# A change to a kernel

A Trainium2 kernel in raw Bass. Each change is traced through the code before it is run; then its result is given, and at the end why.

## The inputs

From the reference program:

~~~python
kernel_name = 'mk_gnn_preln_d2_gnn_r8_71c7cb'
~~~

The reference program's inputs, by name, type and shape:

~~~text
x: float32 [1024, 512]
src: int32 [16384]
dst: int32 [16384]
L0_gnn_Wq: float32 [512, 512]
L0_gnn_bq: float32 [512]
L0_gnn_Wk: float32 [512, 512]
L0_gnn_bk: float32 [512]
L0_gnn_Wv: float32 [512, 512]
L0_gnn_bv: float32 [512]
L1_gnn_W1: float32 [512, 512]
L1_gnn_b1: float32 [512]
L1_gnn_gamma: float32 [512]
L1_gnn_beta: float32 [512]
L1_gnn_W2: float32 [512, 512]
L1_gnn_b2: float32 [512]
~~~

## The kernel

This version passes the check below. Parts that the changes do not touch are left out, as marked.

~~~python
from contextlib import ExitStack
import concourse.bass as bass
from concourse import mybir
P = 128
N = 1024
D = 512
E = 16384
NT = N // P
KC = D // P
NCH = E // P
HALF = 512
WIN = 64
NW = N // WIN
UNROLL = 2
RING = 8
ORDER = (14, 15) + tuple(range(14))
ITEM_BANKS = 4
LOADS = 2
XT = 4
EXACT = 4096.0
SCALE = float(D) ** -0.5
NEG = -1.0e6
EPS = 1e-5
ALU = mybir.AluOpType
ACT = mybir.ActivationFunctionType
AX = mybir.AxisListType
F32 = mybir.dt.float32
F32R = mybir.dt.float32r
BF16 = mybir.dt.bfloat16
F16 = mybir.dt.float16
I32 = mybir.dt.int32
I16 = mybir.dt.int16
U8 = mybir.dt.uint8
def gnn_kernel(nc, x, src, dst, Wq, bq, Wk, bk, Wv, bv, W1, b1, gamma, beta, W2, b2, out):
    ctx = ExitStack()
    def sb(name, shape, dt, where=ctx):
        return where.enter_context(nc.sbuf_tensor(name, shape, dt))
    def shared(*groups):
        made = []
        for g in groups:
            s = ExitStack()
            made += [sb(name, shape, dt, s) for name, shape, dt in g]
            s.close()
        return made
    def hold(name, kib):
        sb(name, [P, 256 * kib], F32)
    hT, pT, w2, _, w2_raw, g32 = shared(
        [("hT", [P, 2, KC, N], F32R)],
        [("pT", [P, 2, 2, NT, P], F32R), ("w2", [P, 2, KC, D], F32R)],
        [("pT_place", [P, 2, 2, NT, P], F32R), ("w2_raw", [P, 2, KC, D], F32)],
        [("g32", [P, KC, N], F32)])
    hold("region_hT", 32)
    wA, wA_raw, x1 = shared([("wA", [P, 2, KC, D], F32R)],
                            [("wA_raw", [P, 2, KC, D], F32)],
                            [("x1", [P, NT, D], F32)])
    hold("region_wA", 16)
    wB, wB_raw = shared([("wB", [P, 2, KC, D], F32R)], [("wB_raw", [P, 2, KC, D], F32)])
    hold("region_wB", 16)
    qh, _, src_oh, edge_i, edge_f, chunk1, hit, reach = shared(
        [("qh", [P, NT, 2, KC * P], F32R)],
        [("qh_first_half", [P, NT // 2, 2, KC * P], F32R), ("src_oh", [P, RING, UNROLL, HALF], BF16)],
        [("edge_i", [P, 2, P], I32), ("edge_f", [P, 2, P], F32), ("chunk1", [P, 2, NCH], F32),
         ("hit", [P, 2, NCH], F32), ("reach", [P, 2, NCH], F32)])
    hold("region_qh", 32)
    kT, cnt = shared([("kT", [P, 2, KC, N], F32R)], [("cnt", [P, NT, N], F32R)])
    hold("region_kT", 32)
    v, zT = shared([("v", [P, NT, 2, D], F32R)], [("zT", [P, 2, KC, N], F32R)])
    hold("region_v", 32)
    T = sb("T", [P, 2, N], F32)
    cnt16 = sb("cnt16", [P, NT, N], I16)
    adj = sb("adj", [P, NT, N], U8)
    xt = sb("xt", [P, XT, D], F32)
    ht, iota = shared([("ht", [P, D], F32)], [("iota", [P, HALF], F16)])
    hold("region_ht", 2)
    vb, iota_w = shared([("vb", [P, 2, D], F32)], [("iota_w", [P, NW, 2 * WIN], F16)])
    hold("region_vb", 4)
    dst_oh = sb("dst_oh", [P, RING, UNROLL, P], BF16)
    ecol = sb("ecol", [P, 2, NCH + UNROLL], F32)
    hnT, res, res_h, adjT = shared(
        [("hnT", [P, 2, KC * P], F32R)],
        [("res", [P, HALF], F32R), ("res_h", [P, 2, P], F32R)],
        [("adjT", [P, 2, N], BF16)])
    hold("region_hnT", 4)
    bias_row = sb("bias_row", [P, 2, D], F32)
    ident = sb("ident", [P, P], F32)
    identb = sb("identb", [P, P], BF16)
    zerob = sb("zerob", [P, P], BF16)
# ... lines 88 to 90 left out
    ext = sb("ext", [P, 2], F32)
    lim = sb("lim", [P, 5], F32)
    lohi = sb("lohi", [1, NW], I32)
    bnst1 = sb("bnst1", [P, NT, 6], F32)
    bnag1 = sb("bnag1", [P, NT, 2], F32)
# ... lines 96 to 101 left out
    smx = sb("smx", [P, 4, NT], F32)
    bnst = sb("bnst", [P, 2, 6], F32)
    bnag = sb("bnag", [P, NT, 2], F32)
    lnb = sb("lnb", [P, 3, NT], F32)
    bnc = sb("bnc", [P, 4, KC], F32)
    ps = ctx.enter_context(nc.psum_tensor("ps", [P, 8, HALF], F32))
    bank = lambda b: ps[:, b, :]
    sem_names = """
    ident_zeroed ident_ready zeros_ready pad_ready iota_ready tables_ready consts
    dst_in src_in ext_ready ext_ps edge_f_ready ecol_ps ecol_ready lim_ready lim_ps bounds_ready
    x_in0 x_in1 x_in2 x_in3 bk_in bcol_in bias_in b1_in
    wA_in0 wA_in1 wB_in0 wB_in1 w2_in0 w2_in1 w_hi w_lo wp_lo
    bn1_ready ln_coef h_ready item_ps item_hi item_lo hT_half_used
    onehots onehots_used c_done c16 adjT_ready loops_added adj_ps adj_evac
    deg_ready degm_ready degm_ps flag_ready dinv_ready
    s_ps mask_set masked top_ready exp_done rinv_ready pT_ps p_hi p_lo pv_ps xb_ready x1_ready
    bn_ready ln2_coef h2_ready h2T_ps h2T_hi h2T_lo w1_ps h1_tmp h1_hi h1_lo
    cnt_act cnt_dve bc_ps bc_ready agg1_ps g_ready g_stats z_coef z_ready z_hi z_lo
    w2_ps h2b_tmp h2b_hi h2b_lo agg2_ps out_ready out_done0 out_done1 out_done2 out_done3
    res_ready res_used pool_step dve_step
    """.split()
    S = {n: ctx.enter_context(nc.semaphore(n)) for n in sem_names}
    first_items = [("h", t, 0) for t in range(KC)]
    behind = [[] for _ in range(NW)]
    behind[0] = [("k", 0, c) for c in range(KC)]
    behind[1] = [("v", 0, 0), ("h", 4, 0), ("v", 1, 0), ("h", 5, 0)]
    behind[2] = [("v", 2, 0), ("h", 6, 0), ("v", 3, 0), ("h", 7, 0)]
    behind[3] = [("k", 1, 0), ("k", 1, 1)]
    behind[4] = [("k", 1, 2)]
    behind[5] = [("k", 1, 3)]
    behind[6] = [("v", 4, 0)]
    behind[7] = [("v", 5, 0)]
    behind[8] = [("v", 6, 0)]
    behind[9] = [("v", 7, 0)]
    behind[11] = [("q", 0, 0)]
    behind[12] = [("q", 0, 1)]
    behind[13] = [("q", 0, 2)]
    behind[14] = [("q", 0, 3)]
    items = first_items + sum(behind, []) + [("q", 1, c) for c in range(KC)]
    nth = lambda item: items.index(item) + 1
    item_bank = lambda item: 4 + items.index(item) % ITEM_BANKS
    adj_bank = lambda i: 2 + i % 2
    block_of = lambda i: ORDER[2 * i] // 2
    def item_dest(item, part):
        what, n, c = item
        if what == "h":
            return hT[:, part, :, n * P:(n + 1) * P]
        if what == "k":
            return kT[:, part, c, n * HALF:(n + 1) * HALF]
        if what == "q":
            return qh[:, 4 * n:4 * n + 4, part, c * P:(c + 1) * P]
        return v[:, n, part, :]
    def item_ps(item):
        ps_ = bank(item_bank(item))
        if item[0] == "h":
            return ps_.rearrange("p (k n) -> p k n", k=KC)
        return ps_.rearrange("p (t n) -> p t n", t=4) if item[0] == "q" else ps_
    weights = [(Wk, wA, wA_raw, "wA_in", 16), (Wv, wB, wB_raw, "wB_in", 16), (Wq, wA, wA_raw, "wA_in", 32),
               (W1, wB, wB_raw, "wB_in", 32), (W2, w2, w2_raw, "w2_in", 16)]
    def weight_load(i, j, what):
        k = KC // LOADS
        w, raw = weights[i][1:3]
        at, part = {"hi": (w, 0), "lo": (w, 1), "raw": (raw, 1)}[what]
        return at[:, part, j * k:(j + 1) * k, :]
    ACT_COUNTS, DVE_COUNTS = (0, 1, 2, 3), (4, 5, 6, 7)
    block = ctx.enter_context(nc.Block())
    @block.sync
    def _(sp):
        sp.dma_start(edge_i[:, 0, :], dst.rearrange("(c j) -> c j", j=P)).then_inc(S["dst_in"], 16)
        sp.dma_start(edge_i[:, 1, :], src.rearrange("(c j) -> c j", j=P)).then_inc(S["src_in"], 16)
        def load_x(n):
            if XT <= n < NT + XT:
                sp.wait_ge(S["h_ready"], n - XT + 1)
            if n >= NT + XT:
                sp.wait_ge(S["x1_ready"], n - NT - XT + 1)
            sp.dma_start(xt[:, n % XT, :], x[(n % NT) * P:(n % NT + 1) * P, :]).then_inc(S[f"x_in{n % XT}"], 16)
        def load_w(i):
            k = KC // LOADS
            for j in range(LOADS):
                sp.dma_start(weight_load(i, j, "raw"), weights[i][0].rearrange("(k p) n -> p k n", p=P)[
                    :, j * k:(j + 1) * k, :]).then_inc(S[f"{weights[i][3]}{j}"], 16)
# ... lines 183 to 185 left out
        sp.dma_start(bcol[:, 1, :], bk.rearrange("(c p) -> p c", p=P),
                     allow_slow_non_contiguous=True).then_inc(S["bk_in"], 16)
        load_w(1)
        for i, b in ((0, bq), (2, gamma), (3, beta)):
            sp.dma_start(bcol[:, i, :], b.rearrange("(c p) -> p c", p=P),
                         allow_slow_non_contiguous=True).then_inc(S["bcol_in"], 16)
        for t in range(XT, NT):
            load_x(t)
        sp.dma_start(bias_row[:, 0, :], bv.rearrange("(o n) -> o n", o=1).to_broadcast([P, D])).then_inc(S["bias_in"], 16)
        sp.dma_start(bias_row[:, 1, :], b1.rearrange("(o n) -> o n", o=1).to_broadcast([P, D])).then_inc(S["b1_in"], 16)
        for t in range(XT):
            load_x(NT + t)
# ... lines 198 to 200 left out
        load_w(3)
        sp.wait_ge(S["item_ps"], len(items))
        load_w(4)
        for t in range(XT, NT):
            load_x(NT + t)
        sp.wait_ge(S["xb_ready"], NT)
        sp.dma_start(bias_row[:, 0, :], b2.rearrange("(o n) -> o n", o=1).to_broadcast([P, D])).then_inc(S["bias_in"], 16)
        for t in range(NT):
            sp.wait_ge(S["out_ready"], t + 1)
            sp.dma_start(out[t * P:(t + 1) * P, :], xt[:, t % XT, :]).then_inc(S[f"out_done{t % XT}"], 16)
        for u in range(XT):
            sp.wait_ge(S[f"out_done{u}"], 16 * NT // XT)
    @block.gpsimd
    def _(pool):
        def pw(out_, in_, w):
            return pool.tensor_tensor(out_, in_, half_pow[:, 0:w], ALU.pow)
        pool.memset(ident[:, :], 0.0).then_inc(S["ident_zeroed"], 1)
        pool.iota(iota_w[:, :, :].rearrange("p w (a d) -> p w a d", a=2), pattern=[[WIN, NW], [N, 2], [1, WIN]], base=0,
                  channel_multiplier=0, allow_small_or_imprecise_dtypes=True)
        pool.iota(win0[:, 0:1], pattern=[[0, 1]], base=0, channel_multiplier=WIN,
                  allow_small_or_imprecise_dtypes=True)
        pool.iota(win0[:, 1:2], pattern=[[0, 1]], base=WIN - 1, channel_multiplier=WIN,
                  allow_small_or_imprecise_dtypes=True)
        pool.iota(chunk1[:, 0, :], pattern=[[1, NCH]], base=1, channel_multiplier=0,
                  allow_small_or_imprecise_dtypes=True)
        pool.iota(chunk1[:, 1, :], pattern=[[-1, NCH]], base=NCH, channel_multiplier=0,
                  allow_small_or_imprecise_dtypes=True).then_inc(S["tables_ready"], 1)
        pool.memset(zerob[:, :], 0.0).then_inc(S["zeros_ready"], 1)
        pool.wait_ge(S["ident_zeroed"], 1)
        pool.affine_select(out=ident[:, :], in_=ident[:, :], compare_op=ALU.not_equal, fill=1.0, base=0,
                           pattern=[[-1, P]], channel_multiplier=1).then_inc(S["ident_ready"], 1)
        pool.iota(iota[:, :], pattern=[[1, HALF]], base=0, channel_multiplier=0,
                  allow_small_or_imprecise_dtypes=True).then_inc(S["iota_ready"], 1)
        pool.memset(half_pow[:, :], -0.5)
        pool.wait_ge(S["ident_ready"], 1)
        pool.tensor_copy(identb[:, :], ident[:, :]).then_inc(S["consts"], 1)
        n_steps = [0]
        def step(ins):
            n_steps[0] += 1
            ins.then_inc(S["pool_step"], 1)
            pool.wait_ge(S["pool_step"], n_steps[0])
        def ln1(t):
            p = slice(t, t + 2)
            pool.wait_ge(S["bn1_ready"], t + 2)
            pool.tensor_scalar(lnc[:, 0, p], bnag1[:, p, 0], -1.0, 0.0, ALU.mult, ALU.add)
            step(pool.tensor_scalar(lnc[:, 1, p], bnag1[:, p, 1], 1.0, EPS, ALU.mult, ALU.add))
            step(pw(lnc[:, 2, p], lnc[:, 1, p], 2))
            pool.tensor_tensor(lnc[:, 3, p], lnc[:, 0, p], lnc[:, 2, p], ALU.mult).then_inc(S["ln_coef"], 2)
        def split_w(i, loads=range(LOADS)):
            for j in loads:
                pool.wait_ge(S["w_hi"], i * LOADS + j + 1)
                pool.tensor_tensor(weight_load(i, j, "lo"), weight_load(i, j, "raw"), weight_load(i, j, "hi").bitcast(F32),
                                   ALU.subtract).then_inc(S["wp_lo"], 1)
# ... lines 254 to 257 left out
        def add_bv(t):
            n = NT + t
            if t == 0:
                pool.wait_ge(S["bias_in"], 16)
            pool.wait_ge(S[f"x_in{n % XT}"], 16 * (n // XT + 1))
            pool.tensor_tensor(xt[:, n % XT, :], xt[:, n % XT, :], bias_row[:, 0, :], ALU.add).then_inc(S["xb_ready"], 1)
        def mask_fill(t):
            if t >= 2:
                pool.wait_ge(S["pT_ps"], t - 1)
            pool.memset(T[:, t % 2, :], NEG / SCALE).then_inc(S["mask_set"], 1)
        def ln2_coef(t):
            pool.wait_ge(S["bn_ready"], t + 1)
            step(pool.tensor_scalar(lnb[:, 0, t:t + 1], bnag[:, t, 1:2], 1.0, EPS, ALU.mult, ALU.add))
            step(pw(lnb[:, 1, t:t + 1], lnb[:, 0, t:t + 1], 1))
            pool.tensor_scalar(lnb[:, 2, t:t + 1], bnag[:, t, 0:1], lnb[:, 1, t:t + 1], -1.0, ALU.mult,
                               ALU.mult).then_inc(S["ln2_coef"], 1)
# ... lines 274 to 297 left out
    def _(act):
        def split_w(i, loads=range(LOADS)):
            for j in loads:
                act.wait_ge(S[f"{weights[i][3]}{j}"], weights[i][4])
                act.activation(weight_load(i, j, "hi"), weight_load(i, j, "raw"),
                               ACT.Copy).then_inc(S["w_hi"], 1)
        def layer_norm(t):
            act.wait_ge(S["ln_coef"], t + 1)
            if t >= KC:
                act.wait_ge(S["item_ps"], nth(("h", t - KC, 0)))
            act.activation(T[:, (t % KC) // 2, (t % 2) * D:(t % 2 + 1) * D], xt[:, t % XT, :], ACT.Relu,
                           bias=lnc[:, 3, t:t + 1], scale=lnc[:, 2, t:t + 1]).then_inc(S["h_ready"], 1)
        def counts(i):
            w = ORDER[i]
            rows = slice(w % 2 * WIN, (w % 2 + 1) * WIN)
            act.wait_ge(S["c_done"], i + 1)
            for a in range(2):
                act.activation(cnt16[rows, w // 2, a * HALF:(a + 1) * HALF], ps[a * WIN:(a + 1) * WIN, i % 2, :], ACT.Copy,
                               accum_out=degp[rows, a, w // 2:w // 2 + 1]).then_inc(S["c16"], 1)
        def adj_out(i):
            act.wait_ge(S["adj_ps"], i + 1)
            act.activation(adj[:, :, block_of(i) * P:(block_of(i) + 1) * P],
                           bank(adj_bank(i)).bitcast(BF16).rearrange("p (s n) -> p s n", s=NT),
                           ACT.Copy).then_inc(S["adj_evac"], 1)
        def hi_of(item):
            what, n, c = item
            act.wait_ge(S["item_ps"], nth(item))
            if what in "kq":
                if item == ("q", 1, 0):
                    act.wait_ge(S["c_done"], NW)
                act.activation(item_dest(item, 0), item_ps(item), ACT.Identity,
                               bias=bcol[:, "qk".index(what), c:c + 1]).then_inc(S["item_hi"], 1)
            else:
                act.activation(item_dest(item, 0), item_ps(item), ACT.Copy).then_inc(S["item_hi"], 1)
        layer_norm(0)
        layer_norm(1)
        split_w(0, (0,))
        layer_norm(2)
        layer_norm(3)
        hi_of(("h", 0, 0))
        hi_of(("h", 1, 0))
        split_w(0, (1,))
        hi_of(("h", 2, 0))
        hi_of(("h", 3, 0))
        act.wait_ge(S["bk_in"], 16)
        for i in range(NW):
            counts(i)
            if i == 1:
                split_w(1)
            if i < 2:
                layer_norm(KC + 2 * i)
                layer_norm(KC + 2 * i + 1)
            if i >= 4 and i % 2 == 0:
                adj_out(i // 2 - 2)
            if i == 10:
                split_w(2)
                act.wait_ge(S["bcol_in"], 48)
            for item in behind[i]:
                hi_of(item)
        adj_out(NT - 2)
        adj_out(NT - 1)
        hi_of(("q", 1, 0))
        def softmax_exp(t):
            act.wait_ge(S["top_ready"], t + 1)
            act.activation(T[:, t % 2, :], T[:, t % 2, :], ACT.Exp, bias=smx[:, 1, t:t + 1], scale=SCALE,
                           accum_out=smx[:, 2, t:t + 1]).then_inc(S["exp_done"], 1)
        def p_hi(t):
            act.wait_ge(S["pT_ps"], t + 1)
            if t >= 2:
                act.wait_ge(S["pv_ps"], t - 1)
            act.activation(pT[:, t % 2, 0, :, :], ps[:, 4:6, :].rearrange("p a (k n) -> p (a k) n", n=P),
                           ACT.Copy).then_inc(S["p_hi"], 1)
        def h2_relu(t):
            act.wait_ge(S["ln2_coef"], t + 1)
            if t >= 1:
                act.wait_ge(S["h2T_ps"], t)
            act.activation(ht[:, :], x1[:, t, :], ACT.Relu, bias=lnb[:, 2, t:t + 1],
                           scale=lnb[:, 1, t:t + 1]).then_inc(S["h2_ready"], 1)
        def h2T_hi(t):
            act.wait_ge(S["h2T_ps"], t + 1)
            if t >= 1:
                act.wait_ge(S["w1_ps"], t)
            act.activation(hnT[:, 0, :], bank(7), ACT.Copy).then_inc(S["h2T_hi"], 1)
        def h1_hi(t):
            act.wait_ge(S["h1_tmp"], t + 1)
            act.activation(qh[:, t, 0, :], vb[:, t % 2, :], ACT.Copy, scale=dinv[:, t:t + 1]).then_inc(S["h1_hi"], 1)
        def count_parts(blocks):
            for b in blocks:
                act.activation(cnt[:, b, :], cnt16[:, b, :], ACT.Copy).then_inc(S["cnt_act"], 1)
        act.wait_ge(S["dinv_ready"], 1)
        for i in range(NT + 2):
# ... lines 389 to 410 left out
            if 0 <= i - 3 < LOADS:
                split_w(4, (i - 3,))
            if i == NT - 1:
                act.wait_ge(S["s_ps"], NT)
# ... lines 415 to 422 left out
        for t in range(NT):
            act.wait_ge(S["h2b_tmp"], t + 1)
            act.activation(qh[:, t, 0, :], vb[:, t % 2, :], ACT.Copy, scale=dinv[:, t:t + 1]).then_inc(S["h2b_hi"], 1)
    @block.vector
    def _(dve):
        n_steps = [0]
        def step(ins):
            n_steps[0] += 1
            ins.then_inc(S["dve_step"], 1)
            dve.wait_ge(S["dve_step"], n_steps[0])
        dve.memset(ecol[:, :, NCH:], -1.0).then_inc(S["pad_ready"], 1)
        dve.wait_ge(S["dst_in"], 16)
        dve.tensor_reduce(ext[:, 0:1], edge_i[:, 0, :], AX.X, ALU.min)
        dve.tensor_reduce(ext[:, 1:2], edge_i[:, 0, :], AX.X, ALU.max).then_inc(S["ext_ready"], 1)
        dve.wait_ge(S["src_in"], 16)
        step(dve.tensor_scalar(edge_f[:, 1, :], edge_i[:, 1, :], float(HALF), float(N), ALU.is_ge, ALU.mult))
        step(dve.tensor_tensor(edge_f[:, 0, :], edge_f[:, 1, :], edge_i[:, 0, :], ALU.add))
        dve.scalar_tensor_tensor(out=edge_f[:, 1, :], in0=edge_f[:, 1, :], scalar=-0.5, in1=edge_i[:, 1, :], op0=ALU.mult,
                                 op1=ALU.add).then_inc(S["edge_f_ready"], 1)
        def stats(t):
            for u in (t, t + 1):
                dve.wait_ge(S[f"x_in{u % XT}"], 16 * (u // XT + 1))
                ins = dve.bn_stats(bnst1[:, u, :], xt[:, u % XT, :])
            step(ins)
            for u in (t, t + 1):
                dve.bn_aggr(bnag1[:, u, :], bnst1[:, u:u + 1, :]).then_inc(S["bn1_ready"], 1)
        stats(0)
        dve.wait_ge(S["tables_ready"], 1)
        dve.wait_ge(S["ext_ps"], 1)
        low, high = (bank(1)[:, a * P:(a + 1) * P] for a in range(2))
        step(dve.tensor_scalar(hit[:, 0, :], low, win0[:, 1:2], None, ALU.is_le))
        step(dve.scalar_tensor_tensor(out=hit[:, 1, :], in0=high, scalar=win0[:, 0:1], in1=hit[:, 0, :], op0=ALU.is_ge,
                                      op1=ALU.mult))
        step(dve.tensor_tensor(reach[:, :, :], hit[:, 1:2, :].to_broadcast([P, 2, NCH]), chunk1[:, :, :], ALU.mult))
        step(dve.tensor_reduce(lim[:, 0:2], reach[:, :, :], AX.X, ALU.max))
        step(dve.tensor_scalar(lim[:, 2:3], lim[:, 1:2], 1.0, -1.0, ALU.max, ALU.mult))
        step(dve.scalar_tensor_tensor(out=lim[:, 3:4], in0=lim[:, 2:3], scalar=float(NCH + 1), in1=lim[:, 0:1], op0=ALU.add,
                                      op1=ALU.max))
        dve.scalar_tensor_tensor(out=lim[:, 4:5], in0=lim[:, 3:4], scalar=256.0, in1=lim[:, 2:3], op0=ALU.mult,
                                 op1=ALU.add).then_inc(S["lim_ready"], 1)
        stats(2)
        dve.wait_ge(S["ecol_ps"], 1)
        dve.tensor_copy(ecol[:, :, 0:NCH], bank(3)[:, 0:2 * P].rearrange("p (a n) -> p a n", a=2)).then_inc(S["ecol_ready"], 1)
        dve.wait_ge(S["lim_ps"], 1)
        dve.tensor_scalar(lohi[0:1, :], bank(2)[0:1, 0:NW], float(NCH), None, ALU.add).then_inc(S["bounds_ready"], 1)
        dve.wait_ge(S["bounds_ready"], 1)
        dve.wait_ge(S["ecol_ready"], 1)
        def adj_cols(i):
            dve.wait_ge(S["c16"], 4 * (i + 1))
            if i >= 2:
                dve.wait_ge(S["adj_ps"], i - 1)
            b = block_of(i)
            dve.tensor_scalar(adjT[:, i % 2, :], cnt16[:, b, :], 1.0, None, ALU.min).then_inc(S["adjT_ready"], 1)
            dve.wait_ge(S["adjT_ready"], i + 1)
            dve.tensor_tensor(cnt16[:, b, b * P:(b + 1) * P], cnt16[:, b, b * P:(b + 1) * P], identb[:, :],
                              ALU.add).then_inc(S["loops_added"], 1)
        def split_w(i, j):
            dve.wait_ge(S["w_hi"], i * LOADS + j + 1)
            dve.tensor_tensor(weight_load(i, j, "lo"), weight_load(i, j, "raw"),
                              weight_load(i, j, "hi").bitcast(F32), ALU.subtract).then_inc(S["w_lo"], 1)
        def lo_of(item):
            what, n, c = item
            dve.wait_ge(S["item_hi"], nth(item))
            hi = item_dest(item, 0).bitcast(F32)
            if what in "kq":
                dve.scalar_tensor_tensor(out=item_dest(item, 1), in0=item_ps(item),
                                         scalar=bcol[:, "qk".index(what), c:c + 1], in1=hi, op0=ALU.add,
                                         op1=ALU.subtract).then_inc(S["item_lo"], 1)
            else:
                dve.tensor_tensor(item_dest(item, 1), item_ps(item), hi, ALU.subtract).then_inc(S["item_lo"], 1)
        made = dve.alloc_register("made")
        dve.reg_mov(made, 0)
        dve.wait_ge(S["pad_ready"], 1)
        dve.wait_ge(S["iota_ready"], 1)
        dve.wait_ge(S["consts"], 1)
        def onehots(i):
            w = ORDER[i]
            bounds = dve.value_load(lohi[0:1, w:w + 1], min_val=256, max_val=257 * NCH)
            first, end = bounds & 255, bounds >> 8
            with dve.Fori(first, end, UNROLL) as c:
                k = dve.snap(made, min_val=0, max_val=NW * NCH // UNROLL)
                slot = k & (RING - 1)
                dve.wait_ge(S["onehots_used"], k + 1)
                for j in range(UNROLL):
                    dve.tensor_scalar(src_oh[:, bass.ds(slot, 1), j, :].rearrange("p a n -> p (a n)"), iota[:, :],
                                      ecol[:, 1, bass.ds(c + j, 1)], None, ALU.is_equal)
                for j in range(UNROLL):
                    made_one = dve.tensor_scalar(dst_oh[:, bass.ds(slot, 1), j, :].rearrange("p a n -> p (a n)"),
                                                 iota_w[:, w, :], ecol[:, 0, bass.ds(c + j, 1)], None, ALU.is_equal)
                made_one.then_inc(S["onehots"], 1)
                dve.reg_add(made, made, 1)
        for i in range(NW):
            if i >= 2:
                for item in behind[i - 2]:
                    lo_of(item)
            if i == 2:
                split_w(1, 0)
                split_w(1, 1)
            onehots(i)
            if i == 0:
                split_w(0, 0)
                lo_of(("h", 0, 0))
                lo_of(("h", 1, 0))
                split_w(0, 1)
                lo_of(("h", 2, 0))
                lo_of(("h", 3, 0))
                dve.wait_ge(S["bk_in"], 16)
            if i < 2:
                stats(KC + 2 * i)
            if i >= 3 and i % 2 == 1:
                adj_cols((i - 3) // 2)
            if i == 11:
                split_w(2, 0)
                split_w(2, 1)
                dve.wait_ge(S["bcol_in"], 48)
        for i in range(NW - 2, NW):
            for item in behind[i]:
                lo_of(item)
        adj_cols(NT - 1)
        step(dve.scalar_tensor_tensor(out=deg[:, :], in0=degp[:, 0, :], scalar=1.0, in1=degp[:, 1, :], op0=ALU.add,
                                      op1=ALU.add))
        dve.tensor_reduce(degm[:, 0:1], deg[:, :], AX.X, ALU.max).then_inc(S["degm_ready"], 1)
        dve.sem_inc(S["deg_ready"], 1)
        lo_of(("q", 1, 0))
        def large_flag():
            dve.wait_ge(S["degm_ps"], 1)
            step(dve.tensor_reduce(degm[0:1, 1:2], bank(6)[0:1, 0:P], AX.X, ALU.max))
            step(dve.tensor_scalar(degm[0:1, 2:3], degm[0:1, 1:2], EXACT, None, ALU.is_gt))
            dve.tensor_copy(flag[0:1, 0:1], degm[0:1, 2:3]).then_inc(S["flag_ready"], 1)
        def mask_and_max(t):
            dve.wait_ge(S["mask_set"], t + 1)
            dve.wait_ge(S["s_ps"], t + 1)
            dve.copy_predicated(T[:, t % 2, :], adj[:, t, :],
                                ps[:, 2 * (t % 2):2 * (t % 2) + 2, :].rearrange("p a n -> p (a n)")
                                ).then_inc(S["masked"], 1)
            dve.wait_ge(S["masked"], t + 1)
            step(dve.tensor_reduce(smx[:, 0, t:t + 1], T[:, t % 2, :], AX.X, ALU.max))
            dve.tensor_scalar(smx[:, 1, t:t + 1], smx[:, 0, t:t + 1], -SCALE, None, ALU.mult).then_inc(S["top_ready"], 1)
        def p_lo(t):
            dve.wait_ge(S["p_hi"], t + 1)
            dve.tensor_tensor(pT[:, t % 2, 1, :, :], ps[:, 4:6, :].rearrange("p a (k n) -> p (a k) n", n=P),
                              pT[:, t % 2, 0, :, :].bitcast(F32), ALU.subtract).then_inc(S["p_lo"], 1)
            dve.wait_ge(S["exp_done"], t + 1)
            dve.reciprocal(smx[:, 3, t:t + 1], smx[:, 2, t:t + 1]).then_inc(S["rinv_ready"], 1)
        def residual(t):
            n = NT + t
            dve.wait_ge(S["xb_ready"], t + 1)
            dve.wait_ge(S["rinv_ready"], t + 1)
            dve.wait_ge(S["pv_ps"], t + 1)
            dve.scalar_tensor_tensor(out=x1[:, t, :], in0=bank(6), scalar=smx[:, 3, t:t + 1], in1=xt[:, n % XT, :],
                                     op0=ALU.mult, op1=ALU.add).then_inc(S["x1_ready"], 1)
            dve.wait_ge(S["x1_ready"], t + 1)
            step(dve.bn_stats(bnst[:, 0, :], x1[:, t, :]))
            dve.bn_aggr(bnag[:, t, :], bnst[:, 0:1, :]).then_inc(S["bn_ready"], 1)
            dve.wait_ge(S["bn_ready"], t + 1)
        def h2T_lo(t):
            dve.wait_ge(S["h2T_hi"], t + 1)
            dve.tensor_tensor(hnT[:, 1, :], bank(7), hnT[:, 0, :].bitcast(F32), ALU.subtract).then_inc(S["h2T_lo"], 1)
        def h1_out(t):
            dve.wait_ge(S["w1_ps"], t + 1)
            dve.tensor_tensor(vb[:, t % 2, :], bank(7), bias_row[:, 1, :], ALU.add).then_inc(S["h1_tmp"], 1)
            dve.wait_ge(S["h1_hi"], t + 1)
            dve.scalar_tensor_tensor(out=qh[:, t, 1, :], in0=vb[:, t % 2, :], scalar=dinv[:, t:t + 1],
                                     in1=qh[:, t, 0, :].bitcast(F32), op0=ALU.mult,
                                     op1=ALU.subtract).then_inc(S["h1_lo"], 1)
# ... lines 588 to 610 left out
        def z_lo(c):
            dve.wait_ge(S["z_hi"], c + 1)
            dve.tensor_tensor(zT[:, 1, c, :], g32[:, c, :], zT[:, 0, c, :].bitcast(F32),
                              ALU.subtract).then_inc(S["z_lo"], 1)
        dve.wait_ge(S["flag_ready"], 1)
        large = dve.value_load(flag[0:1, 0:1], min_val=0, max_val=1)
        def rest_of_counts(g, cols, h_cols=None):
            with dve.If(large > 0):
                with dve.Fori(0, NT) as d:
                    dve.wait_ge(S["res_used"], d + g * NT + 1)
                    w = cols.stop - cols.start
                    if h_cols:
                        dve.tensor_copy(res_h[:, :, :], qh[:, bass.ds(d, 1), :, h_cols].rearrange(
                            "p t a n -> p (t a) n").bitcast(F32))
                    dve.tensor_tensor(res[:, 0:w], cnt16[:, bass.ds(d, 1), cols].rearrange("p t n -> p (t n)"),
                                      cnt[:, bass.ds(d, 1), cols].rearrange("p t n -> p (t n)").bitcast(F32),
                                      ALU.subtract).then_inc(S["res_ready"], 1)
# ... lines 628 to 644 left out
        for t in range(NT + 1):
            if t < NT:
                dve.wait_ge(S["w2_ps"], t + 1)
                if t >= 2:
                    dve.wait_ge(S["h2b_lo"], t - 1)
                dve.tensor_tensor(vb[:, t % 2, :], bank(t), bias_row[:, 0, :], ALU.add).then_inc(S["h2b_tmp"], 1)
            if t >= 1:
                u = t - 1
# ... lines 653 to 656 left out
        for t in range(NT):
# ... lines 658 to 661 left out
            dve.scalar_tensor_tensor(out=xt[:, t % XT, :], in0=bank(t), scalar=dinv[:, t:t + 1],
                                     in1=x1[:, t, :], op0=ALU.mult, op1=ALU.add).then_inc(S["out_ready"], 1)
    @block.tensor
    def _(pe):
        def three(out_, stat, mov, first, last):
            pe.matmul(out_, stat(1), mov(0), start=first, stop=False)
            pe.matmul(out_, stat(0), mov(1), start=False, stop=False)
            return pe.matmul(out_, stat(0), mov(0), start=False, stop=last)
        pe.wait_ge(S["ident_ready"], 1)
        pe.wait_ge(S["ext_ready"], 1)
        for a in range(2):
            m = pe.transpose(bank(1)[:, a * P:(a + 1) * P], ext[:, a:a + 1].to_broadcast([P, P]), ident[:, :])
        m.then_inc(S["ext_ps"], 1)
        pe.wait_ge(S["edge_f_ready"], 1)
        for a in range(2):
            m = pe.transpose(bank(3)[:, a * P:(a + 1) * P], edge_f[:, a, :], ident[:, :])
        m.then_inc(S["ecol_ps"], 1)
        pe.wait_ge(S["lim_ready"], 1)
        pe.transpose(bank(2)[:, 0:P], lim[:, 4:5].to_broadcast([P, P]), ident[:, :]).then_inc(S["lim_ps"], 1)
        def adj_turn(i):
            pe.wait_ge(S["adjT_ready"], i + 1)
            if i < 2:
                pe.wait_ge(S["bounds_ready"], 1)
            if i >= 2:
                pe.wait_ge(S["adj_evac"], i - 1)
            for s in range(NT):
                m = pe.transpose(bank(adj_bank(i)).bitcast(BF16)[:, s * P:(s + 1) * P],
                                 adjT[:, i % 2, s * P:(s + 1) * P], identb[:, :])
            m.then_inc(S["adj_ps"], 1)
        pe.wait_ge(S["zeros_ready"], 1)
        pe.wait_ge(S["consts"], 1)
        pe.sem_inc(S["onehots_used"], RING)
        used = pe.alloc_register("used")
        pe.reg_mov(used, 0)
        def make(item):
            what, n, c = item
            i = nth(item)
            if i > ITEM_BANKS:
                pe.wait_ge(S["item_lo"], i - ITEM_BANKS)
            if what == "h":
                pe.wait_ge(S["h_ready"], n + 1)
                for k in range(KC):
                    m = pe.transpose(bank(item_bank(item))[:, k * P:(k + 1) * P],
                                     T[:, (n % KC) // 2, (n % 2) * D + k * P:(n % 2) * D + (k + 1) * P], ident[:, :])
                m.then_inc(S["item_ps"], 1)
                return
            pe.wait_ge(S["item_lo"], nth(("h", n if what == "v" else 4 * n + 3, 0)))
            if (n, c) == (0, 0):
                pe.wait_ge(S["w_lo"], LOADS * ("kvq".index(what) + 1))
            if item == ("q", 1, 2):
                pe.wait_ge(S["flag_ready"], 1)
            for k in range(KC):
                if what == "v":
                    m = three(bank(item_bank(item)), lambda a: hT[:, a, k, n * P:(n + 1) * P],
                              lambda a: wB[:, a, k, :], k == 0, k == KC - 1)
                else:
                    m = three(bank(item_bank(item)), lambda a: wA[:, a, k, c * P:(c + 1) * P],
                              lambda a: hT[:, a, k, n * HALF:(n + 1) * HALF], k == 0, k == KC - 1)
                if (item, k) == (("q", 1, KC - 1), KC // 2 - 1):
                    m.then_inc(S["hT_half_used"], 1)
            m.then_inc(S["item_ps"], 1)
        def counts(i):
            w = ORDER[i]
            if i >= 2:
                pe.wait_ge(S["c16"], 2 * (i - 1))
            pe.matmul(ps[:, i % 2, 0:32], zerob[:, :], zerob[:, 0:32], start=True, stop=False, skip_group_check=True)
            bounds = pe.value_load(lohi[0:1, w:w + 1], min_val=256, max_val=257 * NCH)
            first, end = bounds & 255, bounds >> 8
            with pe.Fori(first, end, UNROLL):
                k = pe.snap(used, min_val=0, max_val=NW * NCH // UNROLL)
                slot = k & (RING - 1)
                pe.wait_ge(S["onehots"], k + 1)
                for j in range(UNROLL):
                    m = pe.matmul(ps[:, i % 2, :], dst_oh[:, bass.ds(slot, 1), j, :].rearrange("p a n -> p (a n)"),
                                  src_oh[:, bass.ds(slot, 1), j, :].rearrange("p a n -> p (a n)"), start=False,
                                  stop=False, skip_group_check=True)
                m.then_inc(S["onehots_used"], 1)
                pe.reg_add(used, used, 1)
            pe.matmul(ps[:, i % 2, 0:32], zerob[:, :], zerob[:, 0:32], start=False, stop=True,
                      skip_group_check=True).then_inc(S["c_done"], 1)
        for item in first_items:
            make(item)
        pe.wait_ge(S["bounds_ready"], 1)
        for i in range(NW):
            counts(i)
            if i >= 4 and i % 2 == 0:
                adj_turn(i // 2 - 2)
            for item in behind[i]:
                make(item)
        adj_turn(NT - 2)
        make(("q", 1, 0))
        adj_turn(NT - 1)
        def scores(t):
            if t == 0:
                pe.wait_ge(S["c16"], 2 * NW)
                pe.wait_ge(S["item_lo"], nth(("q", 0, KC - 1)))
            if t == 1:
                pe.wait_ge(S["adj_evac"], NT)
            if t == 4:
                pe.wait_ge(S["item_lo"], len(items))
            if t >= 2:
                pe.wait_ge(S["masked"], t - 1)
# ... lines 764 to 770 left out
        def p_turn(t):
            pe.wait_ge(S["exp_done"], t + 1)
            if t == 0:
                pe.wait_ge(S["item_lo"], nth(("q", 1, 1)))
            if t >= 1:
                pe.wait_ge(S["p_lo"], t)
            for k in range(NT):
                m = pe.transpose(ps[:, 4 + k // 4, (k % 4) * P:(k % 4 + 1) * P], T[:, t % 2, k * P:(k + 1) * P],
                                 ident[:, :])
            m.then_inc(S["pT_ps"], 1)
        def weighted_v(t):
            pe.wait_ge(S["p_lo"], t + 1)
            if t == 0:
                pe.wait_ge(S["item_lo"], nth(("q", 1, 2)))
            if t >= 1:
                pe.wait_ge(S["x1_ready"], t)
            for k in range(NT):
                m = three(bank(6), lambda a: pT[:, t % 2, a, k, :], lambda a: v[:, k, a, :], k == 0, k == NT - 1)
            m.then_inc(S["pv_ps"], 1)
        def h2_turn(t):
            pe.wait_ge(S["h2_ready"], t + 1)
            if t == 0:
                pe.wait_ge(S["item_lo"], nth(("q", 1, 3)))
            if t >= 1:
                pe.wait_ge(S["h1_tmp"], t)
            for k in range(KC):
                m = pe.transpose(bank(7)[:, k * P:(k + 1) * P], ht[:, k * P:(k + 1) * P], ident[:, :])
            m.then_inc(S["h2T_ps"], 1)
        def times_w1(t):
            pe.wait_ge(S["h2T_lo"], t + 1)
            if t == 0:
                pe.wait_ge(S["wp_lo"], LOADS)
            for k in range(KC):
                m = three(bank(7), lambda a: hnT[:, a, k * P:(k + 1) * P], lambda a: wB[:, a, k, :],
                          k == 0, k == KC - 1)
            m.then_inc(S["w1_ps"], 1)
        def rest_of_counts(g, product):
            with pe.If(large > 0):
                with pe.Fori(0, NT) as d:
                    pe.wait_ge(S["res_ready"], d + g * NT + 1)
                    product(1, d)
                    product(0, d).then_inc(S["res_used"], 1)
        def agg1(groups, ds):
            for g in groups:
                c, n = divmod(g, 2)
# ... lines 816 to 831 left out
        for i in range(NT):
            scores(i)
            if i == 0:
                pe.wait_ge(S["degm_ready"], 1)
                pe.wait_ge(S["item_lo"], nth(("q", 0, 2)))
                pe.transpose(bank(6)[:, 0:P], degm[:, 0:1].to_broadcast([P, P]), ident[:, :]).then_inc(S["degm_ps"], 1)
                make(("q", 1, 1))
            if i >= 1:
# ... lines 840 to 872 left out
        def times_w2(t, ks):
            if 0 in ks:
                pe.wait_ge(S["g_ready"], t + 1)
            for k in ks:
                m = three(bank(t), lambda a: zT[:, a, k, t * P:(t + 1) * P], lambda a: w2[:, a, k, :],
                          k == 0, k == KC - 1)
            if KC - 1 in ks:
                m.then_inc(S["w2_ps"], 1)
# ... lines 881 to 887 left out
        for k in range(2, KC):
            pe.wait_ge(S["z_lo"], k + 1)
            for t in range(NT):
                times_w2(t, (k,))
        def agg2(t, ds):
            for d in ds:
                if t == 0:
# ... lines 895 to 912 left out
_INS = ["x", "src", "dst", "L0_gnn_Wq", "L0_gnn_bq", "L0_gnn_Wk", "L0_gnn_bk", "L0_gnn_Wv", "L0_gnn_bv",
        "L1_gnn_W1", "L1_gnn_b1", "L1_gnn_gamma", "L1_gnn_beta", "L1_gnn_W2", "L1_gnn_b2"]
def kernel(**inputs):
# ... lines 916 to 920 left out
    for name in _INS:
        a = np.ascontiguousarray(inputs[name])
        arrays[name + "_in"] = a
        args.append(nc.dram_tensor(name + "_in", a.shape, mybir.dt.from_np(a.dtype), kind="ExternalInput").ap())
    args.append(nc.dram_tensor("out_0", (N, D), F32, kind="ExternalOutput").ap())
# ... lines 926 to 929 left out
~~~

## The check

Each version is built for the chip and then run in the instruction-level simulator with its race detector on. The run must end, and the outputs must be finite and agree with the reference within bounds. A version can fail by a data race, a semaphore race, a deadlock, NaN or inf, wrong values, a read of memory that it has not written, or a refusal by the build. The simulator fills memory that was never written with NaN and refuses most reads of bytes that still belong to an earlier tile.

## Change 1, to the kernel above

~~~diff
--- before.py
+++ after.py
@@ -11,8 +11,8 @@
 HALF = 512
 WIN = 64
 NW = N // WIN
-UNROLL = 2
-RING = 8
+UNROLL = 4
+RING = 4
 ORDER = (14, 15) + tuple(range(14))
 ITEM_BANKS = 4
 LOADS = 2
@@ -72,10 +72,12 @@
     xt = sb("xt", [P, XT, D], F32)
     ht, iota = shared([("ht", [P, D], F32)], [("iota", [P, HALF], F16)])
     hold("region_ht", 2)
-    vb, iota_w = shared([("vb", [P, 2, D], F32)], [("iota_w", [P, NW, 2 * WIN], F16)])
+    vb, iota_w, dcol, drel = shared([("vb", [P, 2, D], F32)],
+                                    [("iota_w", [P, 2 * WIN, UNROLL], F16), ("dcol", [P, NCH + UNROLL], F16),
+                                     ("drel", [P, 2, NCH + UNROLL], F16)])
     hold("region_vb", 4)
-    dst_oh = sb("dst_oh", [P, RING, UNROLL, P], BF16)
-    ecol = sb("ecol", [P, 2, NCH + UNROLL], F32)
+    dst_oh = sb("dst_oh", [P, RING, P, UNROLL], BF16)
+    ecol = sb("ecol", [P, NCH + UNROLL], F32)
     hnT, res, res_h, adjT = shared(
         [("hnT", [P, 2, KC * P], F32R)],
         [("res", [P, HALF], F32R), ("res_h", [P, 2, P], F32R)],
@@ -108,7 +110,7 @@
     bank = lambda b: ps[:, b, :]
     sem_names = """
     ident_zeroed ident_ready zeros_ready pad_ready iota_ready tables_ready consts
-    dst_in src_in ext_ready ext_ps edge_f_ready ecol_ps ecol_ready lim_ready lim_ps bounds_ready
+    dst_in src_in ext_ready ext_ps edge_f_ready ecol_ps ecol_ready drel_ready lim_ready lim_ps bounds_ready
     x_in0 x_in1 x_in2 x_in3 bk_in bcol_in bias_in b1_in
     wA_in0 wA_in1 wB_in0 wB_in1 w2_in0 w2_in1 w_hi w_lo wp_lo
     bn1_ready ln_coef h_ready item_ps item_hi item_lo hT_half_used
@@ -122,22 +124,11 @@
     """.split()
     S = {n: ctx.enter_context(nc.semaphore(n)) for n in sem_names}
     first_items = [("h", t, 0) for t in range(KC)]
-    behind = [[] for _ in range(NW)]
-    behind[0] = [("k", 0, c) for c in range(KC)]
-    behind[1] = [("v", 0, 0), ("h", 4, 0), ("v", 1, 0), ("h", 5, 0)]
-    behind[2] = [("v", 2, 0), ("h", 6, 0), ("v", 3, 0), ("h", 7, 0)]
-    behind[3] = [("k", 1, 0), ("k", 1, 1)]
-    behind[4] = [("k", 1, 2)]
-    behind[5] = [("k", 1, 3)]
-    behind[6] = [("v", 4, 0)]
-    behind[7] = [("v", 5, 0)]
-    behind[8] = [("v", 6, 0)]
-    behind[9] = [("v", 7, 0)]
-    behind[11] = [("q", 0, 0)]
-    behind[12] = [("q", 0, 1)]
-    behind[13] = [("q", 0, 2)]
-    behind[14] = [("q", 0, 3)]
-    items = first_items + sum(behind, []) + [("q", 1, c) for c in range(KC)]
+    ahead = [[("k", 0, 0), ("k", 0, 1)], [("k", 0, 2), ("k", 0, 3)],
+             [("v", 0, 0), ("h", 4, 0)], [("v", 1, 0), ("h", 5, 0)], [("v", 2, 0), ("h", 6, 0)], [("v", 3, 0), ("h", 7, 0)],
+             [("v", 4, 0)], [("k", 1, 0), ("k", 1, 1)], [("k", 1, 2), ("k", 1, 3)], [("v", 5, 0)], [("v", 6, 0)],
+             [("v", 7, 0)], [("q", 0, 0)], [("q", 0, 1)], [("q", 0, 2)], [("q", 0, 3)]]
+    items = first_items + sum(ahead, []) + [("q", 1, c) for c in range(KC)]
     nth = lambda item: items.index(item) + 1
     item_bank = lambda item: 4 + items.index(item) % ITEM_BANKS
     adj_bank = lambda i: 2 + i % 2
@@ -215,7 +206,7 @@
         def pw(out_, in_, w):
             return pool.tensor_tensor(out_, in_, half_pow[:, 0:w], ALU.pow)
         pool.memset(ident[:, :], 0.0).then_inc(S["ident_zeroed"], 1)
-        pool.iota(iota_w[:, :, :].rearrange("p w (a d) -> p w a d", a=2), pattern=[[WIN, NW], [N, 2], [1, WIN]], base=0,
+        pool.iota(iota_w[:, :, :].rearrange("p (a d) u -> p a d u", a=2), pattern=[[N, 2], [1, WIN], [0, UNROLL]], base=0,
                   channel_multiplier=0, allow_small_or_imprecise_dtypes=True)
         pool.iota(win0[:, 0:1], pattern=[[0, 1]], base=0, channel_multiplier=WIN,
                   allow_small_or_imprecise_dtypes=True)
@@ -329,21 +320,20 @@
                                bias=bcol[:, "qk".index(what), c:c + 1]).then_inc(S["item_hi"], 1)
             else:
                 act.activation(item_dest(item, 0), item_ps(item), ACT.Copy).then_inc(S["item_hi"], 1)
-        layer_norm(0)
-        layer_norm(1)
-        split_w(0, (0,))
-        layer_norm(2)
-        layer_norm(3)
+        for t in range(KC):
+            layer_norm(t)
         hi_of(("h", 0, 0))
         hi_of(("h", 1, 0))
-        split_w(0, (1,))
+        split_w(0, (0,))
         hi_of(("h", 2, 0))
         hi_of(("h", 3, 0))
+        split_w(0, (1,))
+        split_w(1)
         act.wait_ge(S["bk_in"], 16)
         for i in range(NW):
+            for item in ahead[i]:
+                hi_of(item)
             counts(i)
-            if i == 1:
-                split_w(1)
             if i < 2:
                 layer_norm(KC + 2 * i)
                 layer_norm(KC + 2 * i + 1)
@@ -352,8 +342,6 @@
             if i == 10:
                 split_w(2)
                 act.wait_ge(S["bcol_in"], 48)
-            for item in behind[i]:
-                hi_of(item)
         adj_out(NT - 2)
         adj_out(NT - 1)
         hi_of(("q", 1, 0))
@@ -430,7 +418,8 @@
             n_steps[0] += 1
             ins.then_inc(S["dve_step"], 1)
             dve.wait_ge(S["dve_step"], n_steps[0])
-        dve.memset(ecol[:, :, NCH:], -1.0).then_inc(S["pad_ready"], 1)
+        dve.memset(dcol[:, NCH:], -1.0)
+        dve.memset(ecol[:, NCH:], -1.0).then_inc(S["pad_ready"], 1)
         dve.wait_ge(S["dst_in"], 16)
         dve.tensor_reduce(ext[:, 0:1], edge_i[:, 0, :], AX.X, ALU.min)
         dve.tensor_reduce(ext[:, 1:2], edge_i[:, 0, :], AX.X, ALU.max).then_inc(S["ext_ready"], 1)
@@ -447,6 +436,7 @@
             for u in (t, t + 1):
                 dve.bn_aggr(bnag1[:, u, :], bnst1[:, u:u + 1, :]).then_inc(S["bn1_ready"], 1)
         stats(0)
+        stats(2)
         dve.wait_ge(S["tables_ready"], 1)
         dve.wait_ge(S["ext_ps"], 1)
         low, high = (bank(1)[:, a * P:(a + 1) * P] for a in range(2))
@@ -460,13 +450,13 @@
                                       op1=ALU.max))
         dve.scalar_tensor_tensor(out=lim[:, 4:5], in0=lim[:, 3:4], scalar=256.0, in1=lim[:, 2:3], op0=ALU.mult,
                                  op1=ALU.add).then_inc(S["lim_ready"], 1)
-        stats(2)
         dve.wait_ge(S["ecol_ps"], 1)
-        dve.tensor_copy(ecol[:, :, 0:NCH], bank(3)[:, 0:2 * P].rearrange("p (a n) -> p a n", a=2)).then_inc(S["ecol_ready"], 1)
+        dve.tensor_copy(dcol[:, 0:NCH], bank(3)[:, 0:NCH]).then_inc(S["ecol_ready"], 1)
+        dve.tensor_copy(ecol[:, 0:NCH], bank(3)[:, P:P + NCH]).then_inc(S["ecol_ready"], 1)
         dve.wait_ge(S["lim_ps"], 1)
         dve.tensor_scalar(lohi[0:1, :], bank(2)[0:1, 0:NW], float(NCH), None, ALU.add).then_inc(S["bounds_ready"], 1)
         dve.wait_ge(S["bounds_ready"], 1)
-        dve.wait_ge(S["ecol_ready"], 1)
+        dve.wait_ge(S["ecol_ready"], 2)
         def adj_cols(i):
             dve.wait_ge(S["c16"], 4 * (i + 1))
             if i >= 2:
@@ -495,38 +485,44 @@
         dve.wait_ge(S["pad_ready"], 1)
         dve.wait_ge(S["iota_ready"], 1)
         dve.wait_ge(S["consts"], 1)
-        def onehots(i):
-            w = ORDER[i]
-            bounds = dve.value_load(lohi[0:1, w:w + 1], min_val=256, max_val=257 * NCH)
+        def targets_of(i):
+            dve.tensor_scalar(drel[:, i % 2, :], dcol[:, :], float(-WIN * ORDER[i]), None,
+                              ALU.add).then_inc(S["drel_ready"], 1)
+        def bounds_of(i):
+            return dve.value_load(lohi[0:1, ORDER[i]:ORDER[i] + 1], min_val=256, max_val=257 * NCH)
+        def onehots(i, bounds):
             first, end = bounds & 255, bounds >> 8
+            dve.wait_ge(S["drel_ready"], i + 1)
             with dve.Fori(first, end, UNROLL) as c:
                 k = dve.snap(made, min_val=0, max_val=NW * NCH // UNROLL)
                 slot = k & (RING - 1)
                 dve.wait_ge(S["onehots_used"], k + 1)
                 for j in range(UNROLL):
                     dve.tensor_scalar(src_oh[:, bass.ds(slot, 1), j, :].rearrange("p a n -> p (a n)"), iota[:, :],
-                                      ecol[:, 1, bass.ds(c + j, 1)], None, ALU.is_equal)
-                for j in range(UNROLL):
-                    made_one = dve.tensor_scalar(dst_oh[:, bass.ds(slot, 1), j, :].rearrange("p a n -> p (a n)"),
-                                                 iota_w[:, w, :], ecol[:, 0, bass.ds(c + j, 1)], None, ALU.is_equal)
-                made_one.then_inc(S["onehots"], 1)
+                                      ecol[:, bass.ds(c + j, 1)], None, ALU.is_equal)
+                dve.tensor_tensor(dst_oh[:, bass.ds(slot, 1), :, :].rearrange("p a n u -> p (a n) u"), iota_w[:, :, :],
+                                  drel[:, i % 2, bass.ds(c, UNROLL)].rearrange("p (o u) -> p o u", o=1).to_broadcast(
+                                      [P, P, UNROLL]), ALU.is_equal).then_inc(S["onehots"], 1)
                 dve.reg_add(made, made, 1)
+        targets_of(0)
+        bounds = bounds_of(0)
+        split_w(0, 0)
+        for t in range(KC):
+            lo_of(("h", t, 0))
+        split_w(0, 1)
+        dve.wait_ge(S["bk_in"], 16)
         for i in range(NW):
-            if i >= 2:
-                for item in behind[i - 2]:
-                    lo_of(item)
             if i == 2:
                 split_w(1, 0)
                 split_w(1, 1)
-            onehots(i)
-            if i == 0:
-                split_w(0, 0)
-                lo_of(("h", 0, 0))
-                lo_of(("h", 1, 0))
-                split_w(0, 1)
-                lo_of(("h", 2, 0))
-                lo_of(("h", 3, 0))
-                dve.wait_ge(S["bk_in"], 16)
+            if i >= 2:
+                for item in ahead[i - 2]:
+                    lo_of(item)
+            now = bounds
+            if i + 1 < NW:
+                targets_of(i + 1)
+                bounds = bounds_of(i + 1)
+            onehots(i, now)
             if i < 2:
                 stats(KC + 2 * i)
             if i >= 3 and i % 2 == 1:
@@ -536,7 +532,7 @@
                 split_w(2, 1)
                 dve.wait_ge(S["bcol_in"], 48)
         for i in range(NW - 2, NW):
-            for item in behind[i]:
+            for item in ahead[i]:
                 lo_of(item)
         adj_cols(NT - 1)
         step(dve.scalar_tensor_tensor(out=deg[:, :], in0=degp[:, 0, :], scalar=1.0, in1=degp[:, 1, :], op0=ALU.add,
@@ -676,8 +672,6 @@
         for a in range(2):
             m = pe.transpose(bank(3)[:, a * P:(a + 1) * P], edge_f[:, a, :], ident[:, :])
         m.then_inc(S["ecol_ps"], 1)
-        pe.wait_ge(S["lim_ready"], 1)
-        pe.transpose(bank(2)[:, 0:P], lim[:, 4:5].to_broadcast([P, P]), ident[:, :]).then_inc(S["lim_ps"], 1)
         def adj_turn(i):
             pe.wait_ge(S["adjT_ready"], i + 1)
             if i < 2:
@@ -720,34 +714,42 @@
                 if (item, k) == (("q", 1, KC - 1), KC // 2 - 1):
                     m.then_inc(S["hT_half_used"], 1)
             m.then_inc(S["item_ps"], 1)
-        def counts(i):
-            w = ORDER[i]
+        def bounds_of(i):
+            return pe.value_load(lohi[0:1, ORDER[i]:ORDER[i] + 1], min_val=256, max_val=257 * NCH)
+        def counts(i, bounds):
             if i >= 2:
                 pe.wait_ge(S["c16"], 2 * (i - 1))
             pe.matmul(ps[:, i % 2, 0:32], zerob[:, :], zerob[:, 0:32], start=True, stop=False, skip_group_check=True)
-            bounds = pe.value_load(lohi[0:1, w:w + 1], min_val=256, max_val=257 * NCH)
             first, end = bounds & 255, bounds >> 8
             with pe.Fori(first, end, UNROLL):
                 k = pe.snap(used, min_val=0, max_val=NW * NCH // UNROLL)
                 slot = k & (RING - 1)
                 pe.wait_ge(S["onehots"], k + 1)
                 for j in range(UNROLL):
-                    m = pe.matmul(ps[:, i % 2, :], dst_oh[:, bass.ds(slot, 1), j, :].rearrange("p a n -> p (a n)"),
+                    m = pe.matmul(ps[:, i % 2, :], dst_oh[:, bass.ds(slot, 1), :, j].rearrange("p a n -> p (a n)"),
                                   src_oh[:, bass.ds(slot, 1), j, :].rearrange("p a n -> p (a n)"), start=False,
                                   stop=False, skip_group_check=True)
                 m.then_inc(S["onehots_used"], 1)
                 pe.reg_add(used, used, 1)
             pe.matmul(ps[:, i % 2, 0:32], zerob[:, :], zerob[:, 0:32], start=False, stop=True,
                       skip_group_check=True).then_inc(S["c_done"], 1)
-        for item in first_items:
-            make(item)
+        make(("h", 0, 0))
+        make(("h", 1, 0))
+        pe.wait_ge(S["lim_ready"], 1)
+        pe.transpose(bank(2)[:, 0:P], lim[:, 4:5].to_broadcast([P, P]), ident[:, :]).then_inc(S["lim_ps"], 1)
+        make(("h", 2, 0))
+        make(("h", 3, 0))
         pe.wait_ge(S["bounds_ready"], 1)
+        bounds = bounds_of(0)
         for i in range(NW):
-            counts(i)
+            for item in ahead[i]:
+                make(item)
+            now = bounds
+            if i + 1 < NW:
+                bounds = bounds_of(i + 1)
+            counts(i, now)
             if i >= 4 and i % 2 == 0:
                 adj_turn(i // 2 - 2)
-            for item in behind[i]:
-                make(item)
         adj_turn(NT - 2)
         make(("q", 1, 0))
         adj_turn(NT - 1)
~~~

### Trace

1. Hunks, in order.
 - Constants: UNROLL 2→4, RING 8→4. Slots, pads and the loop step change.
 - Buffers: `iota_w` becomes [P,128,4] F16. New F16 `dcol` [P,132] and `drel` [P,2,132] sit beside it over `vb`. `dst_oh` becomes [P,4,128,4]. `ecol` becomes [P,132] and holds the source only.
 - Semaphores: `drel_ready` is added.
 - Items: `behind` becomes `ahead`, 16 lists, with new `nth` numbers and banks 4 to 7.
 - Pool: new iota pattern for `iota_w`.
 - ACT: layer norms 0 to 3 first, `split_w(1)` before the loop, `hi_of(ahead[i])` before `counts(i)`.
 - DVE: two pad memsets, `stats(2)` earlier, two copies from bank 3, `targets_of`, prefetched bounds, one `tensor_tensor` for four dst one-hots, `lo_of` of `ahead[i-2]`.
 - PE: lim transpose after items h0 and h1, bounds prefetched, stationary `[:, slot, :, j]`, items before counts.

2. Space. `iota_w` takes 128·4·2 = 1024 B, `dcol` 264 B, `drel` 528 B: 1816 B inside `hold("region_vb", 4)`, which is 4096 B. `dst_oh` stays at 16·128 elements and `src_oh` at 16·512, so `src_oh` still fills the second 16 KiB of region_qh. `ecol` shrinks. No growth.

3. Are the new comparisons exact? `edge_f[:,0]` is dst plus 1024 when src≥512, at most 2047, an integer that F16 holds exactly. `drel` subtracts 64w with w≤15, so the magnitude stays below 2048. `iota_w` has 0..63 and 1024..1087, each repeated four times through `[0, UNROLL]`. For the lower half, d−64w lies in −960..1023 and can meet only 0..63. For the upper half it lies in 64..2047, so it cannot meet 0..63, and it meets 1024..1087 only when d is in the window. The pad gives −1−64w, which meets nothing. The value match is unchanged.

4. Loop ends. `end` is at most 128 and c at most 127; `ds(c, 4)` then reads 127..130, inside 132, and even a conservative c=128 ends at 132. `ecol` index c+3 is at most 131. Does overshoot count edges twice? Chunks past `end` hold no dst of the window, because `end` comes from the last chunk that reaches it, so their one-hots are zero. An unaligned `first` only shifts the groups. At most 32 trips per window fit the snap limit 16·128//4 = 512.

5. First reads of new names. The pads of `dcol` and `ecol` are memset in order on DVE, with `pad_ready` on the second, and DVE waits for it before `targets_of(0)`. `dcol[0:128]` and `ecol[0:128]` each increment `ecol_ready`, and DVE waits for 2. `iota_w` is written by Pool before the iota that increments `tables_ready`, which DVE waits for. Everything read has been written.

6. `drel` double buffer. At i=0: target 0 was written before the loop, target 1 goes to row 1, then `wait_ge(drel_ready, 1)` covers row 0. At i=7: target 8 goes to row 0, then the wait for 8 covers target 7 in row 1. At i=15 nothing is written and the wait for 16 is met by target 15. Could target i+1 overwrite a row that `onehots(i-1)` still reads? Both run on DVE. The Trainium skill says the VectorE queue is strict FIFO and that a next op does not start until the pipe empties, unless it is not held; its warning about DRAIN concerns stale reads after writes, not a later write overtaking an earlier read. The read comes first here, so it closes.

7. Ring. PE adds RING=4 at the start. DVE trip k waits `onehots_used` ≥ k+1. Trip 4 (slot 0) needs 5, which means PE trip 0 has finished; trip 9 (slot 1) needs 10, PE trip 5 finished. `onehots` is incremented by the `tensor_tensor`, which follows the four `src_oh` writes on the same queue. PE waits k+1 and increments on its fourth matmul. Both sides use the same `lohi`, so trip counts agree.

8. Operand legality. The `tensor_tensor` has output [P,128,4] BF16, in0 [P,128,4] F16, and in1 [P,1,4] broadcast to [P,128,4], all in SBUF from partition 0. An odd c gives a 2-byte-aligned start, which the Trainium skill's operand rule allows for 16-bit types. The stationary operand steps 4 elements over 128 columns; the later dim stays inside the partition, and the step is within the weight-load range. The merge `(a n)` has a=1. The iota output [P,2,64,4] agrees with its three-entry pattern.

9. Prologue cycles. PE: ext, edge transposes, h0, h1, lim. h0 and h1 need ACT layer norms 0 and 1, hence Pool's `ln1(0)` and DVE `stats(0)`. DVE then does `stats(2)` without needing PE, and issues `lim_ready` after `ext_ps`. Only `lim_ps` holds DVE until PE passes h1, and that path does not need DVE's later work. ACT `split_w(1)` needs `wB_in*`, issued by SP before the `load_x(4)` wait. DVE `split_w(0,0)` needs `w_hi` 1, which ACT issues after h1. Pool's own order is partly left out and unchanged; the printed waits form no cycle.

10. Item numbers: h0..3 = 1..4, k0 = 5..8, v0 9, h4 10, v1 11, h5 12, v2 13, h6 14, v3 15, h7 16, v4 17, k1 = 18..21, v5..v7 = 22..24, q0 = 25..28, q1 = 29..32. Can PE at `ahead[i]` stall on `item_lo` that DVE gives only after PE's `counts(i)`? DVE gives `ahead[i-2]` before `onehots(i)`, and any two neighbouring lists hold at most 4 items, so need −4 stays within that.
 - i=1: k(0,3) needs 4, given before the loop.
 - i=2: v0 needs 5 and `w_lo` 4; DVE at i=2 does `split_w(1,·)` and items 5 and 6 first. h4 needs `h_ready` 5, from `stats(4)` after `onehots(0)` and ACT at i=0.
 - i=7: k(1,0) needs h7 = 16, in `ahead[5]`, given at DVE i=7 before its one-hots.
 - i=12: q(0,0) needs 21 and `w_lo` 6; DVE splits Wq at i=11 after ACT at i=10. k(1,3) was made at i=8, so wA is free by then, though SP's wait for that load is left out.
 - i=15: q(0,3) needs 24, given at DVE i=13.
The order of `hi_of`, `lo_of` and `make` is the same list on all three engines, so `item_hi` and `item_lo` thresholds name the right item.

11. ACT and adjacency. ACT at i does `ahead[i]` and then waits `c_done` i+1; PE makes those items before `counts(i)`, so there is no inversion. PE `counts(i)` waits `c16` 2(i−1), given by ACT `counts(i-2)`. `adj_cols(0)` at DVE i=3 needs `c16` 4, from counts 0 and 1. `adj_turn(0)` follows PE `counts(4)`, and `adj_out(0)` follows ACT `counts(4)`. In the tail, `lo_of` of lists 14 and 15 precedes `adj_cols(7)`; q(1,0) needs only 25. It closes.

12. Banks. Lim uses bank 2 while DVE may read bank 1 or 3, so they are apart. `counts(1)` in bank 1 and `adj_turn` in banks 2 and 3 come after `bounds_ready`, which DVE issues after all its reads there. `qh`'s second half is written only after `c_done` NW at q(1,0).

13. Prefetched bounds stay in a register across a loop, two at a time. Is that safe? `large` is likewise loaded once and used across `Fori` bodies, and `made` and `used` are separate registers. The number of loads is still 16 per engine. `lohi` is finished before `bounds_ready`.

14. No fault was met. The riskiest new access is the four-wide `drel[:, i % 2, bass.ds(c, UNROLL)]`. It is closed by the 132-column size, the pad memset and `wait_ge(S["drel_ready"], i + 1)`. The next risk is the item reorder, closed by the at-most-four count of step 10. The forecast is a pass, with some doubt left for unprinted lines.

Verdict before the run: it passes the check (chance of passing: 85 in 100).

### Result

The version failed with a data race.

~~~text
RaceCondition: Single-core race (core 0)
WRITE(drel) without proper synchronization with prior op READ(drel) which is DVE instruction #97, but this WRITE is only synchronized with DVE instructions through #92.
Prior Instruction I-970 : DVE TensorTensor out=[dt.bfloat16@dst_oh_set:R[DVE_tmp_979][[2048, 128], [1, 512]]] in=[dt.float16@iota_w_set:[[512, 128], [1, 512]], dt.float16@drel_set:R[DVE_tmp_973][[264, 128], [0, 128], [1, 4]]] op=AluOpType.is_equal  update:S[onehots]++1
Current Instruction I-990 : DVE TensorScalarPtr out=[dt.float16@drel_set:[[264, 128], [1, 132]]] in=[dt.float16@dcol_set:[[132, 128], [1, 132]], -128] op0=AluOpType.add reverse0=False op1=AluOpType.bypass reverse1=False apply_transpose=False is_tensor_scalar_addr=False is_scalar_tensor_tensor=False is_tensor_tensor_scan=False negate_second_output=False  update:S[drel_ready]++1
~~~

## Trying a fix

The current instruction adds -128, which is -WIN * ORDER[4]: it is `targets_of(4)`, issued at i=3 into row 0 of `drel`. `onehots(2)` has just read row 0 in its `tensor_tensor`, DVE instruction #97, while the write is synchronized only through #92. `onehots(3)` waits for `drel_ready` too late, and that wait for 4 covers `targets_of(3)`, issued before `onehots(2)`. Step 6 let queue order stand in for the missing completion wait. The change's two-row `drel`, refilled one window ahead, set this off. A repair must put a completed wait or an explicit drain between a row's last read and its refill. Four rows supply it from waits already present: `targets_of(i + 1)` reuses the row of `onehots(i - 3)`; `onehots(i - 1)` has waited for `targets_of(i - 1)`, issued after those reads. This keeps the prefetch and adds no stall on PE.

~~~diff
--- before.py
+++ after.py
@@ -75,5 +75,5 @@
     vb, iota_w, dcol, drel = shared([("vb", [P, 2, D], F32)],
                                     [("iota_w", [P, 2 * WIN, UNROLL], F16), ("dcol", [P, NCH + UNROLL], F16),
-                                     ("drel", [P, 2, NCH + UNROLL], F16)])
+                                     ("drel", [P, 4, NCH + UNROLL], F16)])
     hold("region_vb", 4)
     dst_oh = sb("dst_oh", [P, RING, P, UNROLL], BF16)
@@ -487,5 +487,5 @@
         dve.wait_ge(S["consts"], 1)
         def targets_of(i):
-            dve.tensor_scalar(drel[:, i % 2, :], dcol[:, :], float(-WIN * ORDER[i]), None,
+            dve.tensor_scalar(drel[:, i % 4, :], dcol[:, :], float(-WIN * ORDER[i]), None,
                               ALU.add).then_inc(S["drel_ready"], 1)
         def bounds_of(i):
@@ -502,5 +502,5 @@
                                       ecol[:, bass.ds(c + j, 1)], None, ALU.is_equal)
                 dve.tensor_tensor(dst_oh[:, bass.ds(slot, 1), :, :].rearrange("p a n u -> p (a n) u"), iota_w[:, :, :],
-                                  drel[:, i % 2, bass.ds(c, UNROLL)].rearrange("p (o u) -> p o u", o=1).to_broadcast(
+                                  drel[:, i % 4, bass.ds(c, UNROLL)].rearrange("p (o u) -> p o u", o=1).to_broadcast(
                                       [P, P, UNROLL]), ALU.is_equal).then_inc(S["onehots"], 1)
                 dve.reg_add(made, made, 1)
~~~

At i=3 the write goes to fresh row 3's successor in the cycle, row 0, last read by `onehots(0)`; the wait for `drel_ready` 3 in `onehots(2)` covers `targets_of(2)`, issued after those reads. The same holds for every later window. `drel` grows to 1056 B, so the group takes 2344 B of the 4096 B in `region_vb`. No wait or count changes, so no new deadlock arises. The remaining doubt is a later fault in the reordered items that this early stop hid. Chance of passing: 86 in 100.

The patched version passed the check.

The pass confirms that four rows, with the existing `drel_ready` waits, order each refill after the row's last reads; the patched version was not run on a chip. The patch cures the fault. It adds no wait and keeps the prefetch and the four-wide comparison. It gives up 528 B of the room in `region_vb`. The three edits were tested only together.

## Why change 1 failed

The rule that decides the case is that a refill on the same DVE queue needs before it an explicit drain, or a wait for an increment that comes only after the row's last read has finished; the message shows that the check does not take queue order for it. Before the change `iota_w` served every window as a constant table, and none of its rows was refilled inside the loop.

Trips 1 and 2 escape because `stats(4)` and `stats(6)` each contain a `step` after the reads. On a chip (not run), harm is unlikely: the Trainium skill gives VectorE strict FIFO, and `lo_of` ops intervene.

The trace in hindsight. Step 6 went wrong. It asked exactly the right question, "Could target i+1 overwrite a row that `onehots(i-1)` still reads?", and closed it with "The read comes first here, so it closes", relying on VectorE's FIFO. It named no semaphore that shows the read finished, although the check includes a race detector.

The printed code gave the hint. In `adj_cols`, DVE reads `cnt16` and then issues `dve.wait_ge(S["adjT_ready"], i + 1)` before updating it in place, which is the same read-then-write pattern. Listing the waits between `onehots(2)` and `targets_of(4)` leaves only the `item_hi` waits for `ahead[1]`, which ACT meets before `counts(1)`. Doing the same for trips 1 and 2 finds `step` inside `stats`, which places the first failure at trip 3.

Step 14 repeated the error: `drel_ready` ≥ i+1 orders the write before its reads. With two rows it does not order those reads before the next write to the row; with the four rows of the patched version it does. The ring and item-order counts of steps 7 and 10 hold.

To carry over. When a change adds a double buffer that one VectorE queue both fills and reads, look for a semaphore wait that proves the last read of a row finished before its refill, since this checker does not accept queue order for it.
